# A change to a kernel

A Trainium2 kernel in raw Bass. Each change is traced through the code before it is run; then its result is given, and at the end why.

## The inputs

From the reference program:

~~~python
kernel_name = 'mk_perceiver_d1_seqx_r2_a02c39'
~~~

The reference program's inputs, by name, type and shape:

~~~text
x: float32 [32, 32, 512]
ctx_1024: float32 [32, 257, 512]
mask_BxS2_bf1: bool [32, 257]
L0_xattn_Wq: float32 [512, 512]
L0_xattn_bq: float32 [512]
L0_xattn_Wkv: float32 [512, 1024]
L0_xattn_bkv: float32 [1024]
L0_xattn_Wo: float32 [512, 512]
L0_xattn_bo: float32 [512]
L0_attn_c_attn_kernel: float32 [1536, 512]
L0_attn_c_attn_bias: float32 [1536]
L0_attn_c_proj_kernel: float32 [512, 512]
L0_attn_c_proj_bias: float32 [512]
L0_ffn_gate_w: float32 [8, 512]
L0_ffn_gate_b: float32 [8]
L0_ffn_expert_w: float32 [8, 512, 512]
L0_ffn_expert_b: float32 [8, 512]
~~~

## The kernel

This version passes the check below. Parts that the changes do not touch are left out, as marked.

~~~python
from contextlib import ExitStack
import numpy as np
import concourse.bass as bass
from concourse import mybir
F32 = mybir.dt.float32
F32R = mybir.dt.float32r
U8 = mybir.dt.uint8
U32 = mybir.dt.uint32
I32 = mybir.dt.int32
ALU = mybir.AluOpType
ACT = mybir.ActivationFunctionType
AX = mybir.AxisListType
P = 128
B, S, D, LK = 32, 32, 512, 257
H, HD = 16, 32
KC = D // P
G = H // 4
TILES = B * S // P
BT = P // S
NE = 8
LKP = LK + 1
EPS = 1e-5
X_SCALE = 64.0 ** -0.5
BLOW = 8.0
A_SCALE = float(np.float32(1.0) / np.sqrt(np.float32(HD)))
WK, WQ, WV, WO, AQ, AK, AV, AP_, E0 = range(9)
SLOT = (0, 1, 2, 3, 1, 0, 2, 3)
R_BQ, R_BV, R_BO, R_AQ, R_AK, R_AV, R_AP = range(7)
C_ID = 0
C_COSK = C_ID + P
C_SINK = C_COSK + LKP
C_COSQ = C_SINK + LKP
C_SINQ = C_COSQ + HD // 2
C_HMX = C_SINQ + HD // 2
C_HMS = C_HMX + 4
C_CAUSAL = C_HMS + 4
C_EYE = C_CAUSAL + S
C_SAME = C_EYE + S
C_ALL = C_SAME + P
SLOTS = 2 * B * S // P + NE - 1
AHEAD = 4
LAST_ROUND = (SLOTS - AHEAD + 1) // AHEAD
POOL_EXPERTS = range(2, 7)
R_BEFORE = 0
R_ONES = R_BEFORE + P
R_IOTA = R_ONES + P
R_TILE = R_IOTA + P
R_UPTO = R_TILE + NE
R_TOKEN = R_UPTO + NE * NE
R_SPARE = R_TOKEN + TILES
R_ALL = R_SPARE + 1
# ... lines 52 to 64 left out
    def angles(n):
        pos = np.float32(10.0) * (np.arange(n, dtype=np.float32) / np.float32(n))
        return (pos[:, None] * inv).astype(np.float32).astype(np.float64)
# ... lines 68 to 82 left out
def perceiver(nc, x_in, ctx_in, ctx_last_in, mask_in, w_in, bias_in, bias_cols_in, gate_w_in, gate_b_in,
              expert_b_in, const_in, route_in, out):
    with ExitStack() as top:
        def sem(name):
            return top.enter_context(nc.semaphore(name))
        def sbuf(stack, name, shape, dt=F32):
            return stack.enter_context(nc.sbuf_tensor(name, shape, dt))
# ... lines 90 to 106 left out
        bank = [top.enter_context(nc.psum_tensor(f"bank{i}", [P, 512], F32)) for i in range(4)]
        quad = top.enter_context(nc.psum_tensor("quad", [P, 4, 512], F32))
# ... lines 109 to 126 left out
        def raw_count(n):
            return 16 * (n // 2 + n % 2)
# ... lines 129 to 135 left out
        def ln_pool(pool, n):
            pool.wait_ge(s_var, n + 1)
            pool.tensor_tensor(rstd[:], vareps[:], neghalf[:], ALU.pow).then_inc(s_rstd, 1)
        with ExitStack() as ph:
            def sb(name, shape, dt=F32):
                return sbuf(ph, name, shape, dt)
# ... lines 142 to 198 left out
                def weight(n):
                    if n == WK + 2:
                        sp.wait_ge(s_wklo, KC)
                    elif n > WK + 2:
                        sp.wait_ge(s_wlo, n - 2)
                    sp.dma_start(wraw[n % 2][:], w_in[n]).then_inc(s_wraw[n % 2], 16)
                def ctx(b, j):
                    sp.dma_start(craw[j % 2][:], ctx_in[b]).then_inc(s_ctx[j % 2], 16)
# ... lines 207 to 218 left out
                sp.wait_ge(s_cllo, 1)
                ctx(1, 1)
                for t in range(1, TILES):
                    sp.dma_start(x[:, t, :], x_in[t * P:(t + 1) * P, :]).then_inc(s_x, 16)
                def step(t, j, last):
                    b = t * BT + j
                    if not (last and j >= BT - 2):
                        sp.wait_ge(s_clo, b + 1)
                        ctx(b + 2, j)
                def body(t, last=False):
                    for j in range(BT):
                        step(t, j, last)
                body(0)
                weight(AQ)
                weight(AK)
                with sp.Fori(1, TILES - 1) as t:
                    body(t)
                body(TILES - 1, last=True)
                weight(AV)
                for i in range(2):
                    sp.wait_ge(s_clo, B - 1 + i)
                    rows = bias_in[R_AQ + 2 * i:R_AQ + 2 * i + 2, :].partition_broadcast(P)
                    sp.dma_start(craw[i][:].rearrange("p c n -> p (c n)")[:, 0:2 * D].rearrange("p (r n) -> p r n", r=2),
                                 rows).then_inc(s_bias2, 16)
                weight(AP_)
            @block.gpsimd
            def _(pool):
                pool.memset(neghalf[:], -0.5).then_inc(s_zero, 1)
                def k_sin(b):
                    pool.wait_ge(s_kev, (b + 1) * 4)
                    if not (isinstance(b, int) and b == 0):
                        pool.wait_ge(s_kr, b)
                    pool.tensor_tensor(ksin[:], kb[:], sink, ALU.mult).then_inc(s_ksin, 1)
                def p_last(b):
                    pool.wait_ge(s_norm, (b + 1) * G)
                    if not (isinstance(b, int) and b == 0):
                        pool.wait_ge(s_last, b)
                    pool.tensor_tensor(pdiag[:], pr[:, :, LK - 1].unsqueeze(2).to_broadcast([P, G, S]), eye,
                                       ALU.mult).then_inc(s_pdiag, 1)
                def q_blocks(b, t, j):
                    pool.wait_ge(s_qt, t + 1)
                    if not (isinstance(b, int) and b < 2):
                        pool.wait_ge(s_sc, (b - 1) * G)
                    q = qt[:, :, j * S:(j + 1) * S].unsqueeze(2).to_broadcast([P, G, 4, S])
                    pool.tensor_tensor(qbd[j % 2][:].rearrange("p g (h q) -> p g h q", h=4), q, hmx,
                                       ALU.mult).then_inc(s_qbd, 1)
                pool.wait_ge(s_const, 16)
                ln_pool(pool, 0)
                k_sin(0)
                q_blocks(0, 0, 0)
                def wo_lo():
                    pool.wait_ge(s_whi, WO)
                    pool.wait_ge(s_wlo, WO - 1)
                    pool.tensor_tensor(wlo[WO][:], wraw[WO % 2][:], whi[WO][:].bitcast(F32),
                                       ALU.subtract).then_inc(s_wlo, 1)
                def body(t, last=False):
                    for j in range(BT):
                        if not (last and j == BT - 1):
                            if j < BT - 1:
                                q_blocks(t * BT + j + 1, t, j + 1)
                            else:
                                q_blocks(t * BT + BT, t + 1, 0)
                            k_sin(t * BT + j + 1)
                        p_last(t * BT + j)
                        if j == 0:
                            ln_pool(pool, t + 1)
                        if j == 0 and isinstance(t, int) and t == 0:
                            wo_lo()
                body(0)
                with pool.Fori(1, TILES - 1) as t:
                    body(t)
                body(TILES - 1, last=True)
                ln_pool(pool, TILES + 1)
            @block.scalar
            def _(act):
                def w_hi(n):
                    act.wait_ge(s_wraw[n % 2], raw_count(n))
                    act.activation(whi[SLOT[n]][:], wraw[n % 2][:], ACT.Copy).then_inc(s_whi, 1)
                def ctx_hi_at(t, j2):
                    b = t * BT + j2
                    act.wait_ge(s_ctx[j2 % 2], (t * 2 + j2 // 2 + 1) * 16)
                    if not (isinstance(b, int) and b < 2):
                        act.wait_ge(s_proj, (b - 1) * 6)
                    act.activation(chi[j2 % 2][:], craw[j2 % 2][:], ACT.Copy).then_inc(s_chi, 1)
                def k_evac(b, m):
                    act.wait_ge(s_proj, b * 6 + m + 1)
                    if m == 0 and not (isinstance(b, int) and b == 0):
                        act.wait_ge(s_kcos, b)
                        act.wait_ge(s_ksin, b)
                    act.activation(kb[:, m, :], proj[m % 3][:, 0:LKP], ACT.Identity,
                                   bias=bias_cols[:, m:m + 1]).then_inc(s_kev, 1)
                def exp(b, g):
                    n = b * G + g
                    act.wait_ge(s_sm, n + 1)
                    if not (isinstance(b, int) and b == 0):
                        act.wait_ge(s_ptp, n - G + 1)
                        if g == 0:
                            act.wait_ge(s_pdiag, b)
                    act.activation(pr[:, g, 0:LK], sm[g % 2][:], ACT.Exp, bias=nmax[:, g:g + 1], scale=-1.0,
                                   accum_out=rsum[:, g:g + 1]).then_inc(s_exp, 1)
                def pt_evac(b, g):
                    n = b * G + g
                    act.wait_ge(s_ptp, n + 1)
                    if not (isinstance(b, int) and n < 2):
                        act.wait_ge(s_av, n - 1)
                    act.activation(pt[g % 2][:], ptp[:, 0:2 * P], ACT.Copy).then_inc(s_pt, 1)
                def o_hi(b, t, j):
                    act.wait_ge(s_osum, b + 1)
                    if j == 0 and not (isinstance(t, int) and t == 0):
                        act.wait_ge(s_wo, t)
                    act.activation(othi[:, :, j * S:(j + 1) * S], osum[:], ACT.Copy).then_inc(s_ohi, 1)
                def mask_bias(b, j):
                    if not (isinstance(b, int) and b < 2):
                        act.wait_ge(s_sm, (b - 1) * G)
                    act.activation(mb[j % 2][:], maskb8[:, b, :], ACT.Copy, bias=-3e38, scale=3e38).then_inc(s_mb, 1)
                def xt_hi(t):
                    act.wait_ge(s_xtp, t + 1)
                    if not (isinstance(t, int) and t == 0):
                        act.wait_ge(s_qmm, t)
                    act.activation(xthi[:], extra.rearrange("p (c n) -> p c n", c=KC), ACT.Copy).then_inc(s_xthi, 1)
                def qt_evac(t):
                    act.wait_ge(s_qtp, t + 1)
                    if not (isinstance(t, int) and t == 0):
                        act.wait_ge(s_qbd, t * BT)
                    act.activation(qt[:], extra.rearrange("p (g n) -> p g n", g=G), ACT.Copy).then_inc(s_qt, 1)
                ctx_hi_at(0, 0)
                for c in range(KC):
                    act.wait_ge(s_wk[c], 16)
                    act.activation(whi[WK][:, c, :], wraw[0][:, c, :], ACT.Copy).then_inc(s_wkhi, 1)
                act.wait_ge(s_biask, 16)
                k_evac(0, 0)
                w_hi(WQ)
                for m in range(1, 4):
                    k_evac(0, m)
                xt_hi(0)
                act.wait_ge(s_clast, 16)
                act.activation(chi[1][:, :, 0:B], craw[1][:, :, 0:B], ACT.Copy).then_inc(s_clhi, 1)
                w_hi(WV)
                act.wait_ge(s_vl, 1)
                ctx_hi_at(0, 1)
                w_hi(WO)
                qt_evac(0)
                act.wait_ge(s_maskin, 16)
                mask_bias(0, 0)
                def body(t, last=False):
                    for j in range(BT):
                        b = t * BT + j
                        more = not (last and j == BT - 1)
                        if more:
                            k_evac(b + 1, 0)
                        if j == 3 and not last:
                            qt_evac(t + 1)
                        if j == 1:
                            xt_hi(t + 1)
                        exp(b, 0)
                        if not (j == 0 and isinstance(t, int) and t == 0):
                            o_hi(b - 1, t if j > 0 else t - 1, (j + BT - 1) % BT)
                        if more:
                            k_evac(b + 1, 1)
                        exp(b, 1)
                        if last and j == 3:
                            act.wait_ge(s_proj, B * 6)
                            w_hi(AV)
                        if more:
                            k_evac(b + 1, 2)
                        pt_evac(b, 0)
                        exp(b, 2)
                        if more:
                            k_evac(b + 1, 3)
                            mask_bias(b + 1, j + 1)
                        pt_evac(b, 1)
                        exp(b, 3)
                        if last and j == 2:
                            act.wait_ge(s_proj, B * 6 - 2)
                            w_hi(AK)
                        if not (last and j >= BT - 2):
                            ctx_hi_at(t, j + 2)
                        pt_evac(b, 2)
                        pt_evac(b, 3)
                        if last and j == 0:
                            act.wait_ge(s_qmm, TILES)
                            w_hi(AQ)
                body(0)
                with act.Fori(1, TILES - 1) as t:
                    body(t)
                body(TILES - 1, last=True)
                o_hi(B - 1, TILES - 1, BT - 1)
            @block.vector
            def _(dve):
                def w_lo(n):
                    dve.wait_ge(s_whi, n)
                    dve.tensor_tensor(wlo[SLOT[n]][:], wraw[n % 2][:], whi[SLOT[n]][:].bitcast(F32),
                                      ALU.subtract).then_inc(s_wlo, 1)
                def ctx_lo(b, j):
                    dve.wait_ge(s_chi, b + 1)
                    dve.tensor_tensor(clo[j % 2][:], craw[j % 2][:], chi[j % 2][:].bitcast(F32),
                                      ALU.subtract).then_inc(s_clo, 1)
                def ln(t, xt):
                    ln_dve_stats(dve, t, xt)
                    dve.wait_ge(s_rstd, t + 1)
                    if not (isinstance(t, int) and t == 0):
                        dve.wait_ge(s_xtp, t)
                    dve.tensor_scalar(xn[:], xt, mv[:, 0:1], rstd[:, 0:1], ALU.subtract,
                                      ALU.mult).then_inc(s_xn, 1)
                def xt_lo(t):
                    dve.wait_ge(s_xthi, t + 1)
                    dve.tensor_tensor(xtlo[:], extra.rearrange("p (c n) -> p c n", c=KC), xthi[:].bitcast(F32),
                                      ALU.subtract).then_inc(s_xtlo, 1)
                def q_rope(t):
                    dve.wait_ge(s_qmm, t + 1)
                    if not (isinstance(t, int) and t == 0):
                        dve.wait_ge(s_qtp, t)
                    dve.tensor_tensor(qb[:], extra, bias[:, R_BQ, :], ALU.add).then_inc(s_qb, 1)
                    dve.wait_ge(s_qb, t + 1)
                    qv = qb[:].rearrange("p (a i) -> p a i", i=16)
                    dve.tensor_tensor(qcos[:].rearrange("p (a i) -> p a i", i=16), qv, cosq, ALU.mult)
                    dve.tensor_tensor(qsin[:].rearrange("p (a i) -> p a i", i=16), qv, sinq,
                                      ALU.mult).then_inc(s_qcos, 1)
                    dve.wait_ge(s_qcos, t + 1)
                    ev, od = slice(0, D // 2), slice(D // 2, D)
                    dve.tensor_tensor(qr[:, :, 0:64], qcos[:, ev].rearrange("p (g n) -> p g n", g=G),
                                      qsin[:, od].rearrange("p (g n) -> p g n", g=G), ALU.subtract)
                    dve.tensor_tensor(qr[:, :, 64:128], qsin[:, ev].rearrange("p (g n) -> p g n", g=G),
                                      qcos[:, od].rearrange("p (g n) -> p g n", g=G), ALU.add).then_inc(s_qr, 1)
                def k_cos(b):
                    dve.wait_ge(s_kev, (b + 1) * 4)
                    dve.tensor_tensor(kcos[:], kb[:], cosk, ALU.mult).then_inc(s_kcos, 1)
                def k_rotate(b, j):
                    dve.wait_ge(s_kcos, b + 1)
                    dve.wait_ge(s_ksin, b + 1)
                    if not (isinstance(b, int) and b < 2):
                        dve.wait_ge(s_sc, (b - 1) * G)
                    pairs = kr[j % 2][:].rearrange("p (a two) n -> p a two n", two=2)
                    for half in range(2):
                        rows = slice(half * 64, half * 64 + 64)
                        dve.tensor_tensor(pairs[0:64, :, half, :], kcos[rows, 0:2, :], ksin[rows, 2:4, :], ALU.subtract)
                        last = dve.tensor_tensor(pairs[64:128, :, half, :], ksin[rows, 0:2, :], kcos[rows, 2:4, :], ALU.add)
                    last.then_inc(s_kr, 1)
                def v_evac(b, j, c):
                    dve.wait_ge(s_proj, b * 6 + 4 + c + 1)
                    if c == 0 and not (isinstance(b, int) and b < 2):
                        dve.wait_ge(s_av, (b - 1) * G)
                    dve.tensor_tensor(v[j % 2][:, c, :], proj[(4 + c) % 3][:], bias[:, R_BV, :],
                                      ALU.add).then_inc(s_vev, 1)
                def masked(b, j, g):
                    n = b * G + g
                    dve.wait_ge(s_sc, n + 1)
                    if g == 0:
                        dve.wait_ge(s_mb, b + 1)
                    if not (isinstance(b, int) and n < 2):
                        dve.wait_ge(s_exp, n - 1)
                    dve.memset(tick[:, g:g + 1], 0.0)
                    dve.tensor_tensor_reduce(sm[g % 2][:], score[g % 2][:, 0:LK], mb[j % 2][:], -BLOW, 3.4e38,
                                             ALU.add, ALU.min, nmax[:, g:g + 1]).then_inc(s_sm, 1)
                def norm(b, g):
                    n = b * G + g
                    dve.wait_ge(s_exp, n + 1)
                    dve.reciprocal(rinv[:, g:g + 1], rsum[:, g:g + 1]).then_inc(s_rinv, 1)
                    dve.wait_ge(s_rinv, n + 1)
                    dve.tensor_scalar(pr[:, g, 0:LK], pr[:, g, 0:LK], rinv[:, g:g + 1], None,
                                      ALU.mult).then_inc(s_norm, 1)
                def o_sum(b):
                    dve.wait_ge(s_last, b + 1)
                    dve.tensor_tensor(olast[:], plast.rearrange("p (g q) -> p g q", g=G),
                                      vlast[:, :, b].unsqueeze(2).to_broadcast([P, G, S]), ALU.mult).then_inc(s_olast, 1)
                    dve.wait_ge(s_olast, b + 1)
                    dve.tensor_tensor(osum[:], av.rearrange("p (g q) -> p g q", g=G), olast[:], ALU.add).then_inc(s_osum, 1)
                def o_lo(b, j):
                    dve.wait_ge(s_ohi, b + 1)
                    dve.tensor_tensor(otlo[:, :, j * S:(j + 1) * S], osum[:],
                                      othi[:, :, j * S:(j + 1) * S].bitcast(F32), ALU.subtract).then_inc(s_olo, 1)
                def add_out(t):
                    dve.wait_ge(s_wo, t + 1)
                    dve.tensor_tensor(x[:, t, :], extra, x[:, t, :], ALU.add).then_inc(s_xwo, 1)
                    dve.wait_ge(s_xwo, t + 1)
                    dve.tensor_tensor(x[:, t, :], x[:, t, :], bias[:, R_BO, :], ALU.add).then_inc(s_xb, 1)
                ctx_lo(0, 0)
                for c in range(KC):
                    dve.wait_ge(s_wkhi, c + 1)
                    dve.tensor_tensor(wlo[WK][:, c, :], wraw[0][:, c, :], whi[WK][:, c, :].bitcast(F32),
                                      ALU.subtract).then_inc(s_wklo, 1)
                dve.wait_ge(s_x0, 16)
                dve.wait_ge(s_zero, 1)
                ln(0, x[:, 0, :])
                w_lo(WQ)
                dve.wait_ge(s_const, 16)
                xt_lo(0)
                k_cos(0)
                dve.wait_ge(s_clhi, 1)
                dve.tensor_tensor(clo[1][:, :, 0:B], craw[1][:, :, 0:B], chi[1][:, :, 0:B].bitcast(F32),
                                  ALU.subtract).then_inc(s_cllo, 1)
                w_lo(WV)
                dve.wait_ge(s_bias, 16)
                q_rope(0)
                dve.wait_ge(s_vl, 1)
                dve.wait_ge(s_biask, 16)
                dve.tensor_tensor(vlast[:], ptp[:, 0:G * B].rearrange("p (g b) -> p g b", g=G),
                                  bias_cols[:, 4:4 + G].unsqueeze(2).to_broadcast([P, G, B]), ALU.add).then_inc(s_vlsb, 1)
                ctx_lo(1, 1)
                k_rotate(0, 0)
                v_evac(0, 0, 0)
                v_evac(0, 0, 1)
                dve.wait_ge(s_x, 16 * (TILES - 1))
                def body(t, first=False, last=False):
                    for j in range(BT):
                        b = t * BT + j
                        more = not (last and j == BT - 1)
                        if j == 1:
                            xt_lo(t + 1)
                        masked(b, j, 0)
                        if not (first and j == 0):
                            o_sum(b - 1)
                        masked(b, j, 1)
                        if not (first and j == 0):
                            o_lo(b - 1, (j + BT - 1) % BT)
                        norm(b, 0)
                        masked(b, j, 2)
                        norm(b, 1)
# ... lines 537 to 551 left out
                            ln(t + 1, x[:, 0 if last else t + 1, :])
                        if j == 2 and not last:
                            q_rope(t + 1)
                        if more:
                            v_evac(b + 1, j + 1, 1)
                        if last and j == 0:
                            w_lo(AQ)
                        if last and j == 2:
                            w_lo(AK)
                        if last and j == 3:
                            ln(TILES + 1, x[:, 1, :])
                body(0, first=True)
                with dve.Fori(1, TILES - 1) as t:
                    body(t)
                body(TILES - 1, last=True)
                o_sum(B - 1)
                o_lo(B - 1, BT - 1)
                add_out(TILES - 1)
            @block.tensor
            def _(pe):
                def xn_transposed(t):
                    pe.wait_ge(s_xn, t + 1)
                    if not (isinstance(t, int) and t == 0):
                        pe.wait_ge(s_qt, t)
                    if not (isinstance(t, int) and t <= 1):
                        pe.wait_ge(s_xwo, t - 1)
                    for c in range(KC):
                        last = pe.transpose(extra[:, c * P:(c + 1) * P], xn[:, c * P:(c + 1) * P], ident)
                    last.then_inc(s_xtp, 1)
                def q_product(t):
                    pe.wait_ge(s_xtlo, t + 1)
                    mm3(pe, extra, lambda c: xthi[:, c, :], lambda c: xtlo[:, c, :],
                        lambda c: whi[WQ][:, c, :], lambda c: wlo[WQ][:, c, :]).then_inc(s_qmm, 1)
                def q_transposed(t):
                    pe.wait_ge(s_qr, t + 1)
                    for g in range(G):
                        last = pe.transpose(extra[:, g * P:(g + 1) * P], qr[:, g, :], ident)
                    last.then_inc(s_qtp, 1)
                def wk_chunk(c):
                    pe.wait_ge(s_wklo, c + 1)
                def k_product(b, j, m):
                    if m == 0:
                        pe.wait_ge(s_clo, b + 1)
                    if not (isinstance(b, int) and b == 0 and m < 3):
                        if m == 0:
                            pe.wait_ge(s_kev, b * 4)
                        elif m < 3:
                            pe.wait_ge(s_vev, b * 2 - 2 + m)
                        else:
                            pe.wait_ge(s_kev, b * 4 + 1)
                    mm3(pe, proj[m % 3][:, 0:LKP],
                        lambda c: whi[WK][:, c, m * P:(m + 1) * P], lambda c: wlo[WK][:, c, m * P:(m + 1) * P],
                        lambda c: chi[j % 2][:, c, :], lambda c: clo[j % 2][:, c, :],
                        before=wk_chunk if isinstance(b, int) and b == 0 and m == 0 else None).then_inc(s_proj, 1)
                def v_product(b, j, u, part):
                    psum = proj[(4 + u) % 3][:]
                    if part == 0:
                        pe.wait_ge(s_kev, b * 4 + 2 + u)
                    for c in (0, 1) if part == 0 else (2, 3):
                        hi, lo = (a[j % 2][:, c, u * P:(u + 1) * P] for a in (chi, clo))
                        pe.matmul(psum, hi, whi[WV][:, c, :], start=(c == 0), stop=False)
                        pe.matmul(psum, hi, wlo[WV][:, c, :], start=False, stop=False)
                        last = pe.matmul(psum, lo, whi[WV][:, c, :], start=False, stop=(c == KC - 1))
                    if part == 1:
                        last.then_inc(s_proj, 1)
                def scores(b, j, g):
                    n = b * G + g
                    if g == 0:
                        pe.wait_ge(s_kr, b + 1)
                        pe.wait_ge(s_qbd, b + 1)
                    if not (isinstance(b, int) and n < 2):
                        pe.wait_ge(s_sm, n - 1)
                    pe.matmul(score[g % 2][:, 0:LK], qbd[j % 2][:, g, :], kr[j % 2][:, g, 0:LK],
                              start=True, stop=True).then_inc(s_sc, 1)
                def probs_transposed(b, g):
                    n = b * G + g
                    pe.wait_ge(s_norm, n + 1)
                    if not (isinstance(b, int) and n == 0):
                        pe.wait_ge(s_pt, n)
                    for c in range(2):
                        last = pe.transpose(ptp[:, c * P:(c + 1) * P], pr[:, g, c * P:(c + 1) * P], ident)
                    last.then_inc(s_ptp, 1)
                def attend(b, t, j, g):
                    n = b * G + g
                    pe.wait_ge(s_pt, n + 1)
                    if g == 0:
                        pe.wait_ge(s_vev, b * 2 + 2)
                        if not (isinstance(b, int) and b == 0):
                            pe.wait_ge(s_osum, b)
                    for c in range(2):
                        for h in range(4):
                            cols = slice(h * HD, h * HD + HD)
                            last = pe.matmul(av[cols, g * S:(g + 1) * S],
                                             v[j % 2][:, c, g * P + h * HD:g * P + h * HD + HD],
                                             pt[g % 2][:, c * P + h * S:c * P + h * S + S], start=(c == 0), stop=(c == 1))
                    last.then_inc(s_av, 1)
                def last_spread(b):
                    pe.wait_ge(s_pdiag, b + 1)
                    pe.matmul(plast, const[:, C_SAME:C_SAME + P], pdiag[:].rearrange("p g q -> p (g q)"),
                              start=True, stop=True).then_inc(s_last, 1)
                def self_product(u):
                    if u == 0:
                        pe.wait_ge(s_xtlo, TILES + 1)
                    pe.wait_ge(s_wlo, AQ + u)
                    if u == 0:
                        pe.wait_ge(s_kev, B * 4)
                    else:
                        pe.wait_ge(s_vev, B * 2 - 2 + u)
                    w = SLOT[AQ + u]
                    mm3(pe, bank[u][:], lambda c: xthi[:, c, :], lambda c: xtlo[:, c, :],
                        lambda c: whi[w][:, c, :], lambda c: wlo[w][:, c, :]).then_inc((s_qp, s_kp, s_vp)[u], 1)
                def out_product(t):
                    pe.wait_ge(s_olo, t * BT + BT)
                    if isinstance(t, int) and t == TILES - 1:
                        pe.wait_ge(s_xtlo, TILES + 1)
                    else:
                        pe.wait_ge(s_qt, t + 2)
                    pe.wait_ge(s_wlo, WO)
                    mm3(pe, extra, lambda c: othi[:, c, :], lambda c: otlo[:, c, :],
                        lambda c: whi[WO][:, c, :], lambda c: wlo[WO][:, c, :]).then_inc(s_wo, 1)
                for m in range(4):
                    k_product(0, 0, m)
                pe.wait_ge(s_const, 16)
                xn_transposed(0)
                pe.wait_ge(s_wlo, WQ)
                q_product(0)
                pe.wait_ge(s_wlo, WV)
                pe.wait_ge(s_cllo, 1)
                for g in range(G):
                    last = mm3(pe, ptp[:, g * B:(g + 1) * B],
                               lambda c: whi[WV][:, c, g * P:(g + 1) * P], lambda c: wlo[WV][:, c, g * P:(g + 1) * P],
                               lambda c: chi[1][:, c, 0:B], lambda c: clo[1][:, c, 0:B])
                last.then_inc(s_vl, 1)
                v_product(0, 0, 0, 0)
                v_product(0, 0, 0, 1)
                q_transposed(0)
                v_product(0, 0, 1, 0)
                v_product(0, 0, 1, 1)
                pe.wait_ge(s_vlsb, 1)
                def body(t, first=False, last=False):
                    for j in range(BT):
                        b = t * BT + j
                        more = not (last and j == BT - 1)
                        if more:
                            k_product(b + 1, j + 1, 0)
                        scores(b, j, 0)
                        if not (first and j == 0):
                            last_spread(b - 1)
                        if j == 1:
                            xn_transposed(t + 1)
                        if j == 3 and not last:
                            q_transposed(t + 1)
                        if more:
                            k_product(b + 1, j + 1, 1)
                        scores(b, j, 1)
                        if more:
                            k_product(b + 1, j + 1, 2)
                        else:
                            self_product(0)
                        probs_transposed(b, 0)
                        if j == 0 and not first:
                            out_product(t - 1)
                        scores(b, j, 2)
                        if more:
                            k_product(b + 1, j + 1, 3)
                        probs_transposed(b, 1)
                        scores(b, j, 3)
                        if more:
                            v_product(b + 1, j + 1, 0, 0)
                        else:
                            self_product(1)
                        attend(b, t, j, 0)
                        if more:
                            v_product(b + 1, j + 1, 0, 1)
                        probs_transposed(b, 2)
                        attend(b, t, j, 1)
                        if more:
                            v_product(b + 1, j + 1, 1, 0)
                        probs_transposed(b, 3)
                        attend(b, t, j, 2)
                        if more:
                            v_product(b + 1, j + 1, 1, 1)
                        if j == 1 and not last:
                            q_product(t + 1)
                        attend(b, t, j, 3)
                body(0, first=True)
                with pe.Fori(1, TILES - 1) as t:
                    body(t)
                body(TILES - 1, last=True)
                last_spread(B - 1)
                self_product(2)
                out_product(TILES - 1)
        with ExitStack() as ph:
            def sb(name, shape, dt=F32):
                return sbuf(ph, name, shape, dt)
            bias = [craw[r // 2][:].rearrange("p c n -> p (c n)")[:, r % 2 * D:(r % 2 + 1) * D] for r in range(4)]
            qkv = [sb(f"{n}_self", [P, D]) for n in "qkv"]
            qt = sb("qt2", [P, H, S])
            kt = sb("kt2", [P, H, S])
            kbd = sb("kbd", [P, H, P])
            pbd = wraw[0][:].rearrange("p c (h n) -> p (c h) n", n=P)
            sm = sb("sm2", [P, G * BT, S])
            smax = sb("smax2", [P, G * BT])
            ssum = sb("ssum2", [P, G * BT])
            sinv = sb("sinv2", [P, G * BT])
            othi = sb("othi2", [P, G, P], F32R)
            otlo = sb("otlo2", [P, G, P], F32R)
            stats3 = sb("stats3", [P, 6])
            mv3 = sb("mv3", [P, 2])
            vareps3 = sb("vareps3", [P, 1])
            rstd3 = sb("rstd3", [P, 1])
            xn3 = sb("xn3", [P, D])
            expert_lo = sb("expert_lo", [P, NE, KC, D], F32R)
            route_c = wraw[0][:].rearrange("p c n -> p (c n)")[:, 0:R_ALL]
            gate_w = sb("gate_w", [P, KC, NE])
            x3t = sb("x3t", [P, KC, P])
            gate_b = sb("gate_b", [P, NE])
            expert_b = sm[0:NE].rearrange("p a k -> p (a k)")
            logits = sb("logits", [P, TILES, NE])
            top8 = sb("top8", [P, TILES, 8])
            idx8 = sb("idx8", [P, TILES, 8], U32)
            expert_of = sb("expert_of", [P, SLOTS], I32)
            gather_row = sb("gather_row", [P, SLOTS], U32)
            add_row = sb("add_row", [P, SLOTS], U32)
            gather_at = [sb(f"gather_at{i}", [P, 1], U32) for i in range(AHEAD)]
            add_at = [sb(f"add_at{i}", [P, 1], U32) for i in range(2)]
            pool_tick = sb("pool_tick", [1, 8])
            used = [R_ALL, 0]
            def carve(*shape, raw=1):
                n = int(np.prod(shape))
                a = wraw[raw][:].rearrange("p c n -> p (c n)")[:, used[raw]:used[raw] + n]
                used[raw] += n
                return a.rearrange("p (a b) -> p a b", b=shape[1]) if len(shape) == 2 else a
            gap, gexp, gden = (carve(TILES, raw=0) for _ in range(3))
            gtop = carve(TILES, 2, raw=0)
            gates = carve(TILES, NE, raw=0)
            slot_gate = carve(SLOTS, raw=0)
            spare = carve(SLOTS, raw=0)
            K2 = 2 * TILES
            chosen = carve(K2, NE)
            kept = carve(TILES + 1, NE)
            prod = carve(K2, NE)
            rank, place, tile_of, whole = carve(K2), carve(K2), carve(K2), carve(K2)
            more = carve(NE, NE)
            tiles, upto, start = carve(NE), carve(NE, NE), carve(NE)
            cum = carve(NE)
            past = carve(SLOTS, NE)
            expert_f = carve(SLOTS)
            in_tile = carve(K2, SLOTS)
            payload = carve(K2, 2 * SLOTS)
            at_place = kbd
            gates_t = [qkv[0][0:NE, :], qkv[1][0:NE, :]]
            xg = [qkv[2], x3t[:].rearrange("p c n -> p (c n)"), xn, xn3]
            expert_raw = expert_lo[:].bitcast(F32)
            expert_hi = wparts
            eyhi, eylo = [xthi, othi], [xtlo, otlo]
            ysb = [qt[:].rearrange("p h q -> p (h q)"), kt[:].rearrange("p h k -> p (h k)")]
            (s_gw, s_gb, s_eb, s_qsb, s_ksb, s_vsb,
             s_qt, s_kt, s_kbd, s_sc, s_causal, s_max, s_msub, s_exp, s_sum, s_sinv, s_norm, s_ptp, s_pbd, s_av, s_ohi,
             s_olo, s_cp, s_xpb, s_xo) = (sem(n) for n in (
                 "gate_w_in", "gate_b_in", "expert_b_in", "self_q_in_sbuf", "self_k_in_sbuf",
                 "self_v_in_sbuf", "self_q_by_batch_d", "self_k_by_batch_d", "self_k_blocks_done", "self_scores_done",
                 "self_scores_masked", "self_max_done", "self_less_max", "self_exp_done", "self_sum_done",
                 "self_sum_inverted", "self_probs_normed", "self_probs_t_done", "self_probs_blocks_done",
                 "self_attn_done",
                 "self_attn_hi_done", "self_attn_lo_done", "self_out_proj_done", "self_x_with_bias",
                 "self_x_with_out_proj"))
            (s_stats3, s_mv3, s_var3, s_rstd3, s_xn3, s_x3t, s_x3d, s_ntp, s_lgp, s_lg, s_ew, s_route_c, s_padded) = (
                sem(n) for n in (
                    "ffn_ln_stats_done", "ffn_ln_mv_done", "ffn_ln_var_done", "ffn_ln_rstd_done", "ffn_ln_xn_done",
                    "ffn_xn_t_in_sbuf", "ffn_xn_stored", "ffn_xn_t_done", "logits_done", "logits_in_sbuf",
                    "expert_weights_in", "route_constants_in", "kept_padded"))
            (s_top, s_idx, s_rt, s_gexp, s_kept, s_rank, s_placed, s_quotient, s_at_place, s_gates, s_gtp, s_gt, s_bias, s_xbias,
             s_payload, s_table, s_experts, s_rows, s_init) = (sem(n) for n in (
                 "top_found", "top_index_found", "route_steps", "gate_exp_done", "kept_done", "ranks_done",
                 "places_done", "quotients_done", "place_onehots_done", "gates_done", "gates_t_done", "gates_t_in_sbuf",
                 "expert_bias_done", "x_with_expert_bias", "payload_done", "slot_table_done", "slot_experts_done",
                 "slot_rows_done", "out_initialised"))
            s_gather = [sem(f"slot_tokens_in{i}") for i in range(AHEAD)]
            (s_gcopy, s_acopy, s_ext, s_exhi, s_exlo, s_ewhi, s_ewlo, s_ewlo_pool, s_y, s_yev, s_add) = (sem(n) for n in (
                "gather_rows_copied", "add_rows_copied", "slot_t_done", "slot_t_hi_done", "slot_t_lo_done",
                "expert_hi_done", "expert_lo_by_dve", "expert_lo_by_pool", "slot_products_done", "slot_outputs_in_sbuf",
                "slot_outputs_added"))
            x3_d = nc.dram_tensor("ffn_xn_scratch", [B * S, D], F32, kind="Internal").ap()
            causal = const[:, C_CAUSAL:C_CAUSAL + S].unsqueeze(1).to_broadcast([P, G * BT, S])
            def over_k(a):
                return a.unsqueeze(2).to_broadcast([P, G * BT, S])
            def first(t):
                return isinstance(t, int) and t == 0
            ring = [bank[i][:] for i in range(4)] + [quad[:, i, :] for i in range(4)]
            b_q, b_k, b_v, b_xt, b_score, b_av, b_cp, b_x3 = ring
            block = ph.enter_context(nc.Block())
            @block.sync
            def _(sp):
                sp.dma_start(gate_w[:], gate_w_in).then_inc(s_gw, 16)
                sp.dma_start(gate_b[:], gate_b_in.unsqueeze(0).partition_broadcast(P)).then_inc(s_gb, 16)
                for e in range(NE):
                    sp.dma_start(expert_raw[:, e, :, :], w_in[E0 + e]).then_inc(s_ew, 16)
                def store_xn3(t):
                    sp.wait_ge(s_xn3, t + 1)
                    sp.dma_start(x3_d[bass.ds(t * P, P), :], xn3[:]).then_inc(s_x3d, 16)
                with sp.Fori(0, TILES - 1) as t:
                    store_xn3(t)
                sp.wait_ge(s_ptp, TILES)
                sp.dma_start(expert_b, expert_b_in).then_inc(s_eb, 16)
                sp.wait_ge(s_av, TILES)
                sp.dma_start(route_c, route_in).then_inc(s_route_c, 16)
                store_xn3(TILES - 1)
                for t in range(TILES):
                    sp.wait_ge(s_xbias, t + 1)
                    sp.dma_start(out[t * P:(t + 1) * P, :], x[:, t, :]).then_inc(s_init, 16)
                sp.dma_start(out[B * S:B * S + P, :], x[:, 0, :]).then_inc(s_init, 16)
                sp.wait_ge(s_init, 16 * (TILES + 1))
                sp.wait_ge(s_add, 16 * SLOTS)
# ... lines 866 to 868 left out
                def less_max(t):
                    pool.wait_ge(s_max, t + 1)
                    pool.tensor_tensor(sm[:], sm[:], over_k(smax[:]), ALU.subtract).then_inc(s_msub, 1)
                def norm(t):
                    pool.wait_ge(s_sinv, t + 1)
                    pool.tensor_tensor(sm[:], sm[:], over_k(sinv[:]), ALU.mult).then_inc(s_norm, 1)
                def ffn_ln(t):
                    pool.wait_ge(s_var3, t + 1)
                    pool.tensor_tensor(rstd3[:], vareps3[:], neghalf[:], ALU.pow).then_inc(s_rstd3, 1)
                def proj_bias(t):
                    pool.wait_ge(s_xn, TILES + t + 1)
                    pool.tensor_tensor(x[:, t, :], x[:, t, :], bias[R_AP - R_AQ], ALU.add).then_inc(s_xpb, 1)
                def proj_lo():
                    pool.wait_ge(s_whi, AP_)
                    pool.wait_ge(s_wlo, AP_ - 1)
                    pool.tensor_tensor(wlo[SLOT[AP_]][:], wraw[AP_ % 2][:], whi[SLOT[AP_]][:].bitcast(F32),
                                       ALU.subtract).then_inc(s_wlo, 1)
# ... lines 886 to 905 left out
                def expert_lo_part(e):
                    pool.wait_ge(s_ewhi, e + 1)
                    pool.tensor_tensor(expert_lo[:, e, :, :], expert_raw[:, e, :, :],
                                       expert_hi[:, e, :, :].bitcast(F32), ALU.subtract).then_inc(s_ewlo_pool, 1)
# ... lines 910 to 913 left out
                def tick(cell):
                    pool.tensor_tensor(pool_tick[:, cell:cell + 1], pool_tick[:, 7:8], pool_tick[:, 7:8], ALU.add)
# ... lines 916 to 940 left out
                def expert_step(i, r):
                    gather(i + AHEAD - 1, (r + AHEAD - 1) % AHEAD)
                    add(i, r % 2)
# ... lines 944 to 955 left out
                def w_hi(n, slot, raw, uses):
                    act.wait_ge(s_wraw[raw], uses)
                    act.activation(whi[slot][:], wraw[raw][:], ACT.Copy).then_inc(s_whi, 1)
                def xt_hi(t):
                    act.wait_ge(s_xtp, TILES + t + 1)
                    act.wait_ge(s_vp, t)
                    act.activation(xthi[:], b_xt.rearrange("p (c n) -> p c n", c=KC), ACT.Copy).then_inc(s_xthi, 1)
                def blocks(dst, src):
                    for b in range(BT):
                        last = act.activation(dst[:].rearrange("p h (b n) -> p h b n", b=BT)[:, :, b, :], src, ACT.Copy,
                                              scale=const[:, C_HMS + b:C_HMS + b + 1])
                    return last
                def k_blocks(t):
                    act.wait_ge(s_kt, t + 1)
                    if not first(t):
                        act.wait_ge(s_sc, t)
                    blocks(kbd, kt[:]).then_inc(s_kbd, 1)
                def p_blocks(t):
                    act.wait_ge(s_ptp, t + 1)
                    if not first(t):
                        act.wait_ge(s_av, t)
                    blocks(pbd, b_xt.rearrange("p (h q) -> p h q", h=H)).then_inc(s_pbd, 1)
                def exp(t):
                    act.wait_ge(s_msub, t + 1)
                    act.activation(sm[:], sm[:], ACT.Exp, scale=A_SCALE).then_inc(s_exp, 1)
                def o_hi(t):
                    act.wait_ge(s_av, t + 1)
                    if not first(t):
                        act.wait_ge(s_cp, t)
                    act.activation(othi[:], b_av.rearrange("p (g n) -> p g n", g=G), ACT.Copy).then_inc(s_ohi, 1)
                def x3_evac(t):
                    act.wait_ge(s_ntp, t + 1)
                    if not first(t):
                        act.wait_ge(s_lgp, t)
                    act.activation(x3t[:], b_x3.rearrange("p (c n) -> p c n", c=KC), ACT.Copy).then_inc(s_x3t, 1)
# ... lines 991 to 1012 left out
                def expert_hi_part(e):
                    act.activation(expert_hi[:, e, :, :], expert_raw[:, e, :, :], ACT.Copy).then_inc(s_ewhi, 1)
# ... lines 1015 to 1030 left out
                def slot_hi(i, r):
                    act.wait_ge(s_ext, i + 1)
                    act.activation(eyhi[r][:], (b_q, b_k)[r].rearrange("p (c n) -> p c n", c=KC),
                                   ACT.Copy).then_inc(s_exhi, 1)
                def gated(i, r):
                    act.wait_ge(s_y, i + 1)
                    if not (isinstance(i, int) and i < 2):
                        act.wait_ge(s_add, (i - 1) * 16)
                    act.activation(ysb[r][:], (b_x3, b_cp)[r], ACT.Copy,
                                   scale=slot_gate[:, bass.ds(i, 1)]).then_inc(s_yev, 1)
                slot_hi(0, 0)
                act.wait_ge(s_rows, 3)
                def expert_step(i, r):
                    slot_hi(i + 1, 1 - r)
                    gated(i, r)
# ... lines 1046 to 1052 left out
            def _(dve):
                def ln_apply(t):
                    dve.wait_ge(s_rstd, TILES + t + 1)
                    dve.wait_ge(s_xtp, TILES + t)
                    dve.tensor_scalar(xn[:], x[:, t, :], mv[:, 0:1], rstd[:, 0:1], ALU.subtract,
                                      ALU.mult).then_inc(s_xn, 1)
# ... lines 1059 to 1074 left out
                def xt_lo(t):
                    dve.wait_ge(s_xthi, TILES + t + 1)
                    dve.tensor_tensor(xtlo[:], b_xt.rearrange("p (c n) -> p c n", c=KC), xthi[:].bitcast(F32),
                                      ALU.subtract).then_inc(s_xtlo, 1)
# ... lines 1079 to 1084 left out
                def q_by_batch(t):
                    dve.wait_ge(s_qsb, t + 1)
                    if not first(t):
                        dve.wait_ge(s_sc, t)
                    dve.transpose(qt[:].rearrange("p h q -> p (h q)"), qkv[0][:]).then_inc(s_qt, 1)
                def k_by_batch(t):
                    dve.wait_ge(s_ksb, t + 1)
                    if not first(t):
                        dve.wait_ge(s_kbd, t)
                    dve.transpose(kt[:].rearrange("p h k -> p (h k)"), qkv[1][:]).then_inc(s_kt, 1)
# ... lines 1095 to 1102 left out
                def inverse_sum(t):
                    dve.wait_ge(s_exp, t + 1)
                    dve.tensor_reduce(ssum[:], sm[:], AX.X, ALU.add).then_inc(s_sum, 1)
                    dve.wait_ge(s_sum, t + 1)
                    dve.reciprocal(sinv[:], ssum[:]).then_inc(s_sinv, 1)
                def o_lo(t):
                    dve.wait_ge(s_ohi, t + 1)
                    dve.tensor_tensor(otlo[:], b_av.rearrange("p (g n) -> p g n", g=G), othi[:].bitcast(F32),
                                      ALU.subtract).then_inc(s_olo, 1)
                def add_out(t):
                    dve.wait_ge(s_cp, t + 1)
                    dve.wait_ge(s_xpb, t + 1)
                    dve.tensor_tensor(x[:, t, :], b_cp, x[:, t, :], ALU.add).then_inc(s_xo, 1)
                def logits_evac(t):
                    dve.wait_ge(s_lgp, t + 1)
                    dve.tensor_tensor(logits[:, t, :], b_x3[:, 0:NE], gate_b[:], ALU.add).then_inc(s_lg, 1)
# ... lines 1119 to 1153 left out
                T = TILES - 1
                def top(t):
                    dve.wait_ge(s_lg, t + 1)
                    dve.max(top8[:, t, :], logits[:, t, :]).then_inc(s_top, 1)
                    dve.wait_ge(s_top, t + 1)
                    dve.max_index(idx8[:, t, :], top8[:, t, :], logits[:, t, :]).then_inc(s_idx, 1)
# ... lines 1160 to 1167 left out
                def expert_lo_part(e):
                    dve.wait_ge(s_ewhi, e + 1)
                    dve.tensor_tensor(expert_lo[:, e, :, :], expert_raw[:, e, :, :],
                                      expert_hi[:, e, :, :].bitcast(F32), ALU.subtract).then_inc(s_ewlo, 1)
# ... lines 1172 to 1180 left out
                def rc(at, n):
                    return route_c[:, at:at + n]
# ... lines 1183 to 1266 left out
                def slot_lo(i, r):
                    dve.wait_ge(s_exhi, i + 1)
                    dve.tensor_tensor(eylo[r][:], (b_q, b_k)[r].rearrange("p (c n) -> p c n", c=KC),
                                      eyhi[r][:].bitcast(F32), ALU.subtract).then_inc(s_exlo, 1)
                def expert_bias(t):
                    dve.wait_ge(s_bias, t + 1)
                    dve.tensor_tensor(x[:, t, :], (b_v, b_xt, b_score, b_av)[t % 4], x[:, t, :],
                                      ALU.add).then_inc(s_xbias, 1)
# ... lines 1275 to 1281 left out
            def _(pe):
                def four_transposes(dst, src):
                    for c in range(KC):
                        last = pe.transpose(dst[:, c * P:(c + 1) * P], src[:, c * P:(c + 1) * P], ident)
                    return last
                def xn_transposed(t):
                    pe.wait_ge(s_xn, TILES + t + 1)
                    if not (isinstance(t, int) and t <= 1):
                        pe.wait_ge(s_pbd, t - 1)
                    four_transposes(b_xt, xn).then_inc(s_xtp, 1)
# ... lines 1292 to 1298 left out
                def scores(t):
                    pe.wait_ge(s_kbd, t + 1)
                    pe.wait_ge(s_qt, t + 1)
                    if not first(t):
                        pe.wait_ge(s_causal, t)
                    for h in range(H):
                        rows, cols = slice(h % 4 * S, h % 4 * S + S), slice(h // 4 * P, h // 4 * P + P)
                        last = pe.matmul(b_score[rows, cols], qt[:, h, :], kbd[:, h, :], start=True, stop=True)
                    last.then_inc(s_sc, 1)
                def probs_transposed(t):
                    pe.wait_ge(s_norm, t + 1)
                    four_transposes(b_xt, sm[:].rearrange("p a k -> p (a k)")).then_inc(s_ptp, 1)
# ... lines 1311 to 1320 left out
                def out_product(t):
                    pe.wait_ge(s_olo, t + 1)
                    if first(t):
                        pe.wait_ge(s_wlo, AP_)
                    else:
                        pe.wait_ge(s_xo, t)
                    mm3(pe, b_cp, lambda c: othi[:, c, :], lambda c: otlo[:, c, :],
                        lambda c: whi[3][:, c, :], lambda c: wlo[3][:, c, :]).then_inc(s_cp, 1)
                def x3_transposed(t):
                    pe.wait_ge(s_xn3, t + 1)
                    if not first(t):
                        pe.wait_ge(s_lg, t)
                    four_transposes(b_x3, xn3).then_inc(s_ntp, 1)
# ... lines 1334 to 1341 left out
                def body(t, depth=2, last=False):
                    qkv_product(t, 0)
                    if depth >= 2:
                        probs_transposed(t - 1)
                    qkv_product(t, 1)
                    if depth == 1:
                        scores(t - 1)
                    qkv_product(t, 2)
                    if depth == 1:
                        probs_transposed(t - 1)
                    attend(t - 1)
                    scores(t)
# ... lines 1354 to 1366 left out
                T = TILES - 1
                probs_transposed(T)
                x3_transposed(T - 1)
                attend(T)
# ... lines 1371 to 1374 left out
                def rc(at, n):
                    return route_c[:, at:at + n]
# ... lines 1377 to 1391 left out
                def bias_product(t):
                    if t >= 4:
                        pe.wait_ge(s_xbias, t - 3)
                    pe.matmul((b_v, b_xt, b_score, b_av)[t % 4], gates_t[t // 4][:, t % 4 * P:(t % 4 + 1) * P], expert_b,
                              start=True, stop=True).then_inc(s_bias, 1)
# ... lines 1397 to 1408 left out
                def slot_transposed(i, r, g):
                    pe.wait_ge(s_gather[r], (g + 1) * 16)
                    if not (isinstance(i, int) and i < 2):
                        pe.wait_ge(s_exlo, i - 1)
                    four_transposes((b_q, b_k)[r % 2], xg[r]).then_inc(s_ext, 1)
# ... lines 1414 to 1425 left out
                def expert_step(i, r, g):
                    slot_transposed(i + 1, (r + 1) % AHEAD, g + (r + 1) // AHEAD)
                    slot_product(i, r % 2)
# ... lines 1429 to 1438 left out
def kernel(**inputs):
# ... lines 1440 to 1444 left out
    def chunks(w):
        return w.reshape(KC, P, -1).transpose(1, 0, 2)
    def even_odd(w):
        return w.reshape(-1, H, HD // 2, 2).transpose(0, 3, 1, 2).reshape(w.shape)
# ... lines 1449 to 1473 left out
    args = [nc.dram_tensor(k, v.shape, _mybir.dt.from_np(v.dtype), kind="ExternalInput").ap() for k, v in arrays.items()]
    out = nc.dram_tensor("out_dram", [B * S + P, D], _mybir.dt.float32, kind="ExternalOutput").ap()
# ... lines 1476 to 1479 left out
~~~

## The check

Each version is built for the chip and then run in the instruction-level simulator with its race detector on. The run must end, and the outputs must be finite and agree with the reference within bounds. A version can fail by a data race, a semaphore race, a deadlock, NaN or inf, wrong values, a read of memory that it has not written, or a refusal by the build. The simulator fills memory that was never written with NaN and refuses most reads of bytes that still belong to an earlier tile. The race detector takes semaphore waits and drains, with what follows from them, as order. Queue order serves between TensorE's matmuls and transposes, except in the row-tile case below; on another engine it does not order a compute instruction's write after an earlier compute instruction's read, whatever the distance. It also counts as data races, when nothing orders them, two engines on one PSUM bank and 32-partition quadrant, reads included; two matmuls from different row tiles of one tiling mode into one bank and quadrant; and two Pool instructions in which different Q7 cores both read or both write the same 16 partitions, the cores being counted from each operand's start partition. A wait on an engine's compute instruction covers its earlier compute instructions. Most reads of SBUF or PSUM bytes last written under another tensor's name are refused, padding included.

## Change 1, to the kernel above

~~~diff
--- before.py
+++ after.py
@@ -699,8 +699,6 @@
                             last_spread(b - 1)
                         if j == 1:
                             xn_transposed(t + 1)
-                        if j == 3 and not last:
-                            q_transposed(t + 1)
                         if more:
                             k_product(b + 1, j + 1, 1)
                         scores(b, j, 1)
@@ -708,10 +706,15 @@
                             k_product(b + 1, j + 1, 2)
                         else:
                             self_product(0)
-                        probs_transposed(b, 0)
+                        if j != 1:
+                            probs_transposed(b, 0)
                         if j == 0 and not first:
                             out_product(t - 1)
                         scores(b, j, 2)
+                        if j == 1:
+                            probs_transposed(b, 0)
+                        if j == 3 and not last:
+                            q_transposed(t + 1)
                         if more:
                             k_product(b + 1, j + 1, 3)
                         probs_transposed(b, 1)
~~~

### Trace

1. Hunks in order.
 - Hunk 1 removes `q_transposed(t + 1)` at j == 3 from its place after `last_spread(b - 1)`. It writes the PSUM view `extra`, waits on s_qr and increments s_qtp.
 - Hunk 2a skips `probs_transposed(b, 0)` at j == 1 in its old place (PSUM `ptp`, wait on s_norm, increment of s_ptp).
 - Hunk 2b puts that call back for j == 1 after `scores(b, j, 2)`.
 - Hunk 2c puts `q_transposed(t + 1)` for j == 3 after `scores(b, j, 2)`, before `k_product(b + 1, j + 1, 3)`.
 - No shape, operand or allocation changes. The total of each semaphore per trip is unchanged. All edits are on TensorE.

2. Move of `probs_transposed(b, 0)` at j == 1, with t = 0, b = 1. Can scores(1,2) now overwrite unread scores? n = 6 and `pe.wait_ge(s_sm, n - 1)` asks for 5, which masked(1,0) raises as the fifth reduction. That instruction is the last reader of score[0], so the wait closes the overwrite without the help of s_norm.

3. Does the same move block anything at j == 1?
 - masked(1,0) needs s_sc 5, s_mb 2 and s_exp 3. scores(1,0) comes earlier on PE, mask_bias(1) was issued in trip j = 0, and batch 0 supplies the exps.
 - probs_transposed(1,0) needs s_norm 5, hence exp(1,0).
 - Ahead of exp(1,0) on ScalarE at j == 1 stand `k_evac(b + 1, 0)` and `xt_hi(t + 1)`. The latter waits for s_xtp 2 from xn_transposed(1), which PE still issues before k_product(2,·,1).
 - pt_evac(1,0) waits for s_ptp 5 and simply comes later; exp(1,2) behind it follows.
 - masked(1,2) needs s_sc 7 and s_exp 5, neither of which depends on pt_evac(1,0).
 This half makes progress.

4. Is `ptp` still protected at j == 1? `pe.wait_ge(s_pt, n)` with n = 4 covers pt_evac(0,3), and s_norm 5 covers the data. The order among the transposes 0, 1, 2, 3 is kept. The lines that place `plast`, `av`, `ptp` and `extra` in banks are left out. A later transpose stays behind norm(1,0), which DVE issues after o_sum(0), the reader of `plast` and `av`.

5. Move of `q_transposed` at j == 3: is `extra` safe? `pe.wait_ge(s_qr, t + 1)` covers q_rope, whose first instruction reads `extra` before qb, qcos and qr. No PE write of `extra` lies between the old place and the new one, since out_product runs at j == 0, and xn_transposed and q_product at j == 1. The data is safe if the instruction is reached.

6. Who waits for s_qtp at j == 3? The ScalarE body runs, in order:
 `k_evac(b + 1, 0)`; `if j == 3 and not last: qt_evac(t + 1)`; then `exp(b, 0)`.
 qt_evac(1) has `act.wait_ge(s_qtp, t + 1)`, here 2. The preamble's `q_transposed(0)` gave 1, so the second must come from q_transposed(1) in trip t = 0, j = 3.

7. What must PE pass first, with b = 3?
 - k_product(4,·,0), scores(3,0), last_spread(2), k_product(4,·,1) with s_vev 7, scores(3,1), k_product(4,·,2).
 - Then, because j != 1, probs_transposed(3,0), n = 12, with `pe.wait_ge(s_norm, n + 1)`, that is 13.
 - Then scores(3,2), and only then q_transposed(1).

8. Can s_norm reach 13? Batches 0 to 2 give 12. The thirteenth is norm(3,0), which has `dve.wait_ge(s_exp, n + 1)`, also 13. Batches 0 to 2 give 12 exps, so the thirteenth is exp(3,0). That stands behind qt_evac(1) on ScalarE, whose queue the Trainium skill describes as strict FIFO. The cycle is:
 - PE at probs_transposed(3,0) waits for norm(3,0);
 - DVE at norm(3,0) waits for exp(3,0);
 - ScalarE at qt_evac(1) waits for s_qtp 2;
 - s_qtp 2 comes from q_transposed(1), behind probs_transposed(3,0) on PE.

9. Could another line break the cycle? s_qtp is incremented only in `q_transposed`, s_norm in this phase only in `norm`, and s_exp only in `exp`. Some of the DVE body is left out, but it follows norm(b,1) and precedes ln, whereas norm(3,0) is printed ahead of it. In the old place q_transposed(1) stood before k_product(4,·,1), ahead of any need for exp(3,0).

10. Other trips: in the last tile j == 3 has no qt_evac and no q_transposed. Middle trips t = 1..6 have the same cycle with b = 4t + 3, but t = 0 is never left.

11. Forecast: no race or bad read was found ahead of it, and the j == 1 move holds through `pe.wait_ge(s_sm, n - 1)`. The j == 3 move closes a wait cycle among PE, DVE and ScalarE in the first tile, on every schedule. The run is expected to stop at batch 3 in a deadlock.

Verdict before the run: it deadlocks (chance of passing: 2 in 100).

### Result

The version deadlocked.

~~~text
DeadlockException: Deadlock detected!
simulate(): machine quiescent with 8 timeline(s) still parked — deadlock:
  Core 0: ACT waits for PE, PE waits for DVE, DVE waits for ACT.
  The program has branches, so an instruction said to be still to come may never run.
  Core 0: ACT is stuck at I-462 (EventSemaphore, just before kernel.py:343): q_t_done (Sem167) is 1 and must be >= 2. PE I-2560 (Matmult, kernel.py:588) would add 1, but comes 7 instructions after I-2551, where PE is stuck; 1 more instruction would add to it.
  Core 0: PE is stuck at I-2551 (EventSemaphore, just before kernel.py:632): probs_normed (Sem154) is 12 and must be >= 13. DVE I-1246 (TensorScalarPtr, kernel.py:478) would add 1, but comes 2 instructions after I-1242, where DVE is stuck; 35 more instructions would add to it.
  Core 0: DVE is stuck at I-1242 (TensorTensor, kernel.py:488): attn_hi_done (Sem158) is 2 and must be >= 3. ACT I-469 (Activation, kernel.py:329) would add 1, but comes 4 instructions after I-462, where ACT is stuck; 9 more instructions would add to it.
  Core 0: SP is stuck at I-6289 (FusedRegOps, just before kernel.py:206): ctx_lo_done (Sem141) is 5 and must be >= 6. DVE I-1280 (TensorTensor, kernel.py:414) would add 1, but comes 25 instructions after I-1242, where DVE is stuck; 6 more instructions would add to it.
  Core 0: PL is stuck at I-185 (EventSemaphore, just before kernel.py:263): q_t_in_sbuf (Sem168) is 1 and must be >= 2. ACT I-463 (Activation, kernel.py:343) would add 1, but comes
~~~

## Trying a fix

Step 8 found this cycle: ACT holds q_t_done at 1 of 2, PE holds probs_normed at 12 of 13. DVE stands one wait earlier than traced, at o_lo(2), attn_hi_done 2 of 3. probs_transposed(3,0) must follow q_transposed(1); moving it keeps both transposes behind scores(b,j,2).

~~~diff
--- before.py
+++ after.py
@@ -707,13 +707,13 @@
                         else:
                             self_product(0)
-                        if j != 1:
+                        if j not in (1, 3):
                             probs_transposed(b, 0)
                         if j == 0 and not first:
                             out_product(t - 1)
                         scores(b, j, 2)
-                        if j == 1:
-                            probs_transposed(b, 0)
                         if j == 3 and not last:
                             q_transposed(t + 1)
+                        if j in (1, 3):
+                            probs_transposed(b, 0)
                         if more:
                             k_product(b + 1, j + 1, 3)
~~~

At b = 3, scores(3,2) needs only s_sm 13, raised by masked(3,0) before o_lo(2). q_transposed(1) then releases qt_evac(1), exp(3,0) and norm(3,0). k_product(4,·,3) remains behind the probability transpose. In the last tile the later transpose also rests on s_sm. Left-out bank placements and DVE lines leave a small risk, as does anything the early deadlock hid in middle tiles. Chance of passing: 91 in 100.

The patched version passed the check.

The pass confirms that the wait cycle is gone in simulation; the patched version was not run on a chip. The patch cures it, keeps `q_transposed(t + 1)` behind `scores(b, j, 2)`, and gives up the earlier `probs_transposed(b, 0)` at j == 3, in the last tile too. "keeps both transposes" is false: that one stood ahead of those scores. "must follow" holds here, with `qt_evac(t + 1)` ahead of `exp(b, 0)`. The lines that place the banks and part of the DVE body are left out, so for these the try rests on the passing run alone.

## Why change 1 failed

The deciding rule is in-order issue with blocking waits: code and message show it, and the Trainium skill's PSUM page calls the ScalarE and VectorE queues strict FIFO. TensorE reorders only weight loads. Before the change, `q_transposed(t + 1)` stood ahead of `probs_transposed(b, 0)`, so `qt_evac(t + 1)` needed no exp of its own batch. A chip would hang too (not run).

The trace in hindsight. Steps 6 to 8 decided it. One detail in step 8 is false: "DVE at norm(3,0) waits for exp(3,0)". DVE stops earlier, at `o_lo(2)`; the `o_hi(2)` that it needs also follows `exp(3, 0)`, so the cycle stands. The failing run got past batch 1, which supports step 3 on the j == 1 move, and the patched version passed with that move in place. Steps 4 and 9 met left-out lines: the bank placement and part of the DVE body. The cycle needs neither.

To carry over. When a producer is moved later on one in-order queue, list every wait it now stands behind, and check whether its consumer stands ahead of what satisfies those waits on its own queue, directly or through a third engine.
